# A change to a kernel

A Trainium2 kernel in raw Bass for eight cores. Each change is traced through the code before it is run; then its result is given, and at the end why.

## The inputs

From the reference program:

~~~python
kernel_name = 'mk_seq_preln_d1_jaxref_1024_a084f7'
def setup_inputs(seed: int = 0):
    np.random.seed(seed)
    _w = jnp.asarray
    def _L0_attn_setup():
        import jax, jax.numpy as jnp
        import numpy as np
        D_MODEL = 1024
        NUM_HEADS = 16
        OMEGA_0 = 30.0
        D_K = D_MODEL // NUM_HEADS
        def _siren_uniform(key, shape, fan_in, omega_0=OMEGA_0):
            bound = np.sqrt(6.0 / fan_in) / omega_0
            return jax.random.uniform(key, shape, minval=-bound, maxval=bound, dtype=jnp.float32)
        key = jax.random.key(seed)
        ks = jax.random.split(key, 9)
        B, S = (2, 2048)
        x = jax.random.normal(ks[0], (B, S, D_MODEL), dtype=jnp.float32)
        Wq = _siren_uniform(ks[1], (D_MODEL, D_MODEL), D_MODEL)
        bq = _siren_uniform(ks[2], (D_MODEL,), D_MODEL)
        Wk = _siren_uniform(ks[3], (D_MODEL, D_MODEL), D_MODEL)
        bk = _siren_uniform(ks[4], (D_MODEL,), D_MODEL)
        Wv = _siren_uniform(ks[5], (D_MODEL, D_MODEL), D_MODEL)
        bv = _siren_uniform(ks[6], (D_MODEL,), D_MODEL)
        Wo = _siren_uniform(ks[7], (D_MODEL, D_MODEL), D_MODEL)
        bo = _siren_uniform(ks[8], (D_MODEL,), D_MODEL)
        return {'x': x, 'Wq': Wq, 'bq': bq, 'Wk': Wk, 'bk': bk, 'Wv': Wv, 'bv': bv, 'Wo': Wo, 'bo': bo}
    _L0_attn_in = _L0_attn_setup()
    def _L0_ffn_setup():
        import jax, jax.numpy as jnp
        import numpy as np
        def _bitlinear(x, w_latent):
            scale = jax.lax.stop_gradient(jnp.clip(jnp.mean(jnp.abs(w_latent), axis=1, keepdims=True), 1e-05, None))
            tern = jnp.clip(jnp.round(w_latent / scale), -1.0, 1.0)
            w = w_latent + jax.lax.stop_gradient(tern - w_latent)
            return x @ (w * scale).T
        key = jax.random.key(seed)
        ks = jax.random.split(key, 6)
        dim, hidden, rank = (1024, 4096, 16)
        B, S = (4, 4096)
        x = jax.random.normal(ks[0], (B, S, dim), dtype=jnp.float32)
        w_fc = 0.02 * jax.random.normal(ks[1], (hidden, dim), dtype=jnp.float32)
        w_proj = 0.02 * jax.random.normal(ks[2], (dim, hidden), dtype=jnp.float32)
        u = 0.02 * jax.random.normal(ks[3], (hidden, rank), dtype=jnp.float32)
        v = 0.02 * jax.random.normal(ks[4], (rank, dim), dtype=jnp.float32)
        fast_b = jax.random.normal(ks[5], (rank, rank), dtype=jnp.float32)
        gate = jnp.float32(0.05)
        return {'x': x, 'fast_b': fast_b, 'w_fc': w_fc, 'w_proj': w_proj, 'u': u, 'v': v, 'gate': gate}
    _L0_ffn_in = _L0_ffn_setup()
    _d = {
        "L0_attn_x": _L0_attn_in["x"],
        "L0_attn_Wq": _L0_attn_in["Wq"],
        "L0_attn_bq": _L0_attn_in["bq"],
        "L0_attn_Wk": _L0_attn_in["Wk"],
        "L0_attn_bk": _L0_attn_in["bk"],
        "L0_attn_Wv": _L0_attn_in["Wv"],
        "L0_attn_bv": _L0_attn_in["bv"],
        "L0_attn_Wo": _L0_attn_in["Wo"],
        "L0_attn_bo": _L0_attn_in["bo"],
        "L0_ffn_fast_b": _L0_ffn_in["fast_b"],
        "L0_ffn_w_fc": _L0_ffn_in["w_fc"],
        "L0_ffn_w_proj": _L0_ffn_in["w_proj"],
        "L0_ffn_u": _L0_ffn_in["u"],
        "L0_ffn_v": _L0_ffn_in["v"],
        "L0_ffn_gate": _L0_ffn_in["gate"],
    }
    _x0 = _d["L0_attn_x"]
    _d["L0_attn_x"] = jax.random.normal(jax.random.fold_in(jax.random.key(seed), 1), (4, 4096, 1024), dtype=_x0.dtype)
    del _x0
    return _d
~~~

## The kernel

This version passes the check below. Parts that the changes do not touch are left out, as marked.

~~~python
import numpy as np
import concourse.bass as bass
import concourse.mybir as mybir
from concourse.bass_utils import run_bass_kernel_spmd
F32 = mybir.dt.float32
F16 = mybir.dt.float16
BF16 = mybir.dt.bfloat16
AF = mybir.ActivationFunctionType
ALU = mybir.AluOpType
AX = mybir.AxisListType
D, T, FF = 1024, 2048, 4096
ZS = 30.0 / 8.0
# ... lines 13 to 15 left out
LCA = 65.0
# ... lines 17 to 23 stand in the diff
def group(g):
# ... lines 25 to 34 left out
    return g - qk_before(g)
# ... lines 36 to 45 stand in the diff
def build_nc():
# ... lines 47 to 49 left out
    def dscr(name, shape, dt):
        return nc.dram_tensor(name, shape, dt, kind="Internal").ap()
    x_h = (din("x_own", [T, D]), din("x_oth", [T, D]))
    xT_h = (din("xT_own", [D, T]), din("xT_oth", [D, T]))
    wT_h = (din("wqT", [D, D]), din("wkT", [D, D]), din("wvT", [D, D]), din("woT", [D, D]))
    bq_h, bk_h = din("bq", [128, 8]), din("bk", [128, 8])
    bv_h, bo_h = din("bv", [128, D]), din("bo", [128, D])
    wfc_h, wfcT_h = din("wfc", [FF, D]), din("wfcT", [D, FF])
    wpj_h, wpjT_h = din("wproj", [D, FF]), din("wprojT", [FF, D])
# ... lines 59 to 71 stand in the diff
    B0 = 16512
    def at(name, off, shape, dt):
        return nc.alloc_sbuf_tensor_at(name, shape, dt, offset=B0 + off).ap()
    def ring(name, off, n, cols, dt, size):
        return [at(f"{name}{i}", off + i * cols * size, [128, cols], dt) for i in range(n)]
    W = ring("W", 0, 3, 8192, F32, 4)
    XP = ring("XP", 98304, 2, 8192, F16, 2)
    XT = ring("XT", 131072, 3, 2048, F32, 4)
    XTOK = ring("XTOK", 155648, 2, 1024, F32, 4)
    BC = at("BC", 163840, [128, 1024], F32)
    TQ = ring("TQ", 167936, 2, 512, F32, 4)
    HL = ring("HL", 172032, 3, 1024, F16, 2)
# ... lines 84 to 111 stand in the diff
    XVS = at("XVS", 18432, [128, 512], BF16)
    U = at("U", 20480, [128, FF], BF16)
    TPJ = (ring("TPJa", 28672, 2, 1024, BF16, 2) + ring("TPJb", 49152, 30, 1024, BF16, 2))
    R2 = at("R2", 143360, [128, 32768], BF16)
    pos = [208896]
    def small(name, cols, dt=F32, size=4):
        ap = at(name, pos[0], [128, cols], dt)
        pos[0] += (cols * size + 31) // 32 * 32
        return ap
    fv = small("fv", 896, BF16, 2)
    idn = small("idn", 128, BF16, 2)
    sfc_m, sfc, sfc2, rfc = (small(n, 32) for n in ("sfc_m", "sfc", "sfc2", "rfc"))
# ... lines 124 to 138 stand in the diff
    wbnd = lambda i: wk[:, 4 + i:5 + i]
    lom = lambda i: wk[:, 8 + i:9 + i]
    sig = lambda i: wk[:, 12 + i:13 + i]
    alpha = lambda i: wk[:, 16 + i:17 + i]
    wtmp = lambda i: wk[:, 20 + i:21 + i]
# ... lines 144 to 160 left out
    def o_t(pc, part, a, n):
        c = (2 * pc + part) * 2048 + a
# ... lines 163 to 165 left out
        return X2T[slot][:, c:c + 512]
# ... lines 167 to 175 stand in the diff
    sem = nc.alloc_semaphore
    s_small, s_bv, s_v = sem("s_small"), sem("s_bv"), sem("s_v")
# ... lines 178 to 189 stand in the diff
    s_x1 = [sem(f"s_x1_{i}") for i in range(2)]
    s_hlst = [sem(f"s_hlst{i}") for i in range(3)]
    s_vst = [sem(f"s_vst{i}") for i in range(2)]
    s_tst = [sem(f"s_tst{i}") for i in range(2)]
    s_x1st = [sem(f"s_x1st{i}") for i in range(3)]
# ... lines 195 to 201 left out
    s_mx, s_mxp, s_wsc = sem("s_mx"), sem("s_mxp"), sem("s_wsc")
# ... lines 203 to 208 stand in the diff
    s_wo, s_xbb, s_wev = sem("s_wo"), sem("s_xbb"), sem("s_wev")
    s_mv2, s_sd2, s_nm2 = sem("s_mv2"), sem("s_sd2"), sem("s_nm2")
    s_xn2, s_hi2, s_lo2 = sem("s_xn2"), sem("s_hi2"), sem("s_lo2")
    s_trh, s_trl, s_trhe, s_trle = sem("s_trh"), sem("s_trl"), sem("s_trhe"), sem("s_trle")
# ... lines 213 to 216 left out
    with nc.Block() as block:
        @block.sync
        def _(sp):
# ... lines 220 to 225 left out
            def load_xT(b, hf):
# ... lines 227 to 229 left out
                src = xT_h[b // 4][hf * 512:(hf + 1) * 512, (b % 4) * 512:(b % 4 + 1) * 512]
                sp.dma_start(out=XT[q % 3].rearrange("p (c t) -> p c t", t=512),
                             in_=src.rearrange("(c p) t -> p c t", p=128)).then_inc(s_xT[q % 3], 16)
            def load_w(i):
                for p in range(4):
                    src = wT_h[i][p * 256:(p + 1) * 256, :]
                    sp.dma_start(out=W[i % 3][:, p * 2048:(p + 1) * 2048]
                                 .rearrange("p (c e) -> p c e", e=1024),
                                 in_=src.rearrange("(c p) e -> p c e", p=128)).then_inc(s_wl[i][p], 16)
# ... lines 239 to 261 stand in the diff
                             in_=VHL[vt % 2].rearrange("p (c e) -> p c e", e=256)
# ... lines 263 to 265 left out
            sp.dma_start(out=gate, in_=gate_h).then_inc(s_small, 16)
# ... lines 267 to 271 left out
            load_xtok(0, 3)
# ... lines 273 to 279 stand in the diff
                for b in range(1, 8):
# ... lines 281 to 289 left out
                        load_xtok(b, 3)
# ... lines 291 to 380 stand in the diff
                    sp.wait_ge(s_x1st[tt % 3], 16 * (tt // 3))
                sp.dma_start(out=XB[tt % 3], in_=x_h[0][tt * 128:(tt + 1) * 128, :]
                             ).then_inc(s_xb[tt % 3], 16)
            def load_tfc(ci):
                if ci >= 2:
                    sp.wait_ge(s_fc, 4 * (ci - 1))
                k = ci % 8
                sp.dma_start(out=TFC[ci % 2].rearrange("p (c f) -> p c f", f=512),
                             in_=tfc_d[:, k * 512:(k + 1) * 512].rearrange("(c p) f -> p c f", p=128)
                             ).then_inc(s_tfc[ci % 2], 16)
            sp.wait_ge(s_pv, 896)
# ... lines 392 to 394 left out
            load_tfc(0)
# ... lines 396 to 407 stand in the diff
                    sp.wait_ge(s_trle, 4 * b + 4)
# ... lines 409 to 433 stand in the diff
                    sp.dma_start(out=X2T[(nb + 1) % 2], in_=x2_d[nb - 1]).then_inc(s_x2ld[(nb + 1) % 2], 16)
                for t in range(4):
                    n = 4 * nb + t
                    sp.wait_ge(s_pjf, 2 * n + 2)
                    r = ORDER[nb] * 512 + t * 128
# ... lines 439 to 444 left out
        def _(pe):
# ... lines 446 to 466 left out
            for g in range(NG):
                b, kind, j = group(g)
                if g == 2:
                    pe.wait_ge(s_v, 16)
# ... lines 471 to 477 stand in the diff
                    stats_rows(b + 1)
# ... lines 479 to 510 left out
            pe.wait_ge(s_fv, 1)
# ... lines 512 to 529 stand in the diff
                u, kt = s // 32, s % 32
# ... lines 531 to 552 stand in the diff
                pe.wait_ge(s_hi2, tt + 1)
                if tt > 0:
                    pe.wait_ge(s_trhe, tt)
                for dc in range(8):
                    x = slice(dc * 128, (dc + 1) * 128)
                    last = pe.transpose(PS[4].bitcast(BF16)[:, x], H2[tt % 2][:, x], idn)
                last.then_inc(s_trh, 1)
# ... lines 560 to 584 left out
            for nb in range(4):
# ... lines 586 to 601 left out
                for f in range(32):
                    c = 32 * nb + f
                    ci = c // 4
# ... lines 605 to 612 left out
                    if f == 0:
                        pe.wait_ge(s_xvs, nb + 1)
                        if nb == 0:
                            pe.wait_ge(s_u, 16)
                    pe.matmul(PS[c % 3], lhsT=U[0:112, f * 128:(f + 1) * 128], rhs=XVS[0:112, :],
                              start=False, stop=True).then_inc(s_fc, 1)
# ... lines 619 to 625 stand in the diff
                    n = 8 * nb + t
# ... lines 627 to 629 left out
                    for f in range(32):
                        if t == 0:
                            pe.wait_ge(s_r2lo, 32 * nb + f + 1)
# ... lines 633 to 638 left out
        def _(ve):
# ... lines 640 to 719 left out
            def fv_task():
# ... lines 721 to 725 left out
                ve.drain()
                for o in (0, 32, 64):
                    ve.tensor_copy(out=o3[:, :, o:o + 16], in_=f3)
# ... lines 729 to 747 stand in the diff
                ve.wait_ge(s_qkt, n + 1)
                if n >= 3:
                    ve.wait_ge(s_hlst[n % 3], 32 * (n // 3))
                h, l = HL[n % 3][:, 0:512], HL[n % 3][:, 512:1024]
                if kind == "q":
                    ve.tensor_scalar(h, TQ[n % 2], 1.0 / LAM, 0.0, ALU.mult, ALU.add)
                else:
                    ve.tensor_copy(out=h, in_=TQ[n % 2])
                ve.drain()
                ve.scalar_tensor_tensor(l, h, -LCA if kind == "q" else -CA, TQ[n % 2],
                                        ALU.mult, ALU.add).then_inc(s_hl, 1)
# ... lines 759 to 783 left out
            for i in range(NG):
# ... lines 785 to 801 left out
                if b < 7:
# ... lines 803 to 808 left out
                    if 6 <= r <= 13:
# ... lines 810 to 824 stand in the diff
                ve.tensor_copy(out=o_t(pc, 0, qt * 512, 512), in_=TA)
# ... lines 826 to 838 stand in the diff
                    w = 2 * tt + eh
# ... lines 840 to 843 left out
                    ve.scalar_tensor_tensor(x, PS[w % 4], gam, x, ALU.mult, ALU.add).then_inc(s_wev, 1)
# ... lines 845 to 857 left out
            def tr_lo(tt):
                slot = tt // 4 % 2
                x = slice((tt % 4) * 128, (tt % 4 + 1) * 128)
                ve.wait_ge(s_trl, tt + 1)
# ... lines 862 to 866 left out
# ... lines 867 to 872 stand in the diff
            def r2_lo(c):
                nb, f = c // 32, c % 32
                ve.wait_ge(s_r2hi, c + 1)
                ve.tensor_tensor(r2(1, f), RT[c % 3], r2(0, f), ALU.subtract).then_inc(s_r2lo, 1)
            ve.wait_ge(s_spj, 16)
            for nb in range(4):
# ... lines 879 to 881 left out
                for f in range(32):
                    c = 32 * nb + f
                    ve.wait_ge(s_rt, c + 1)
                    ve.scalar_tensor_tensor(RT[c % 3], PS[c % 3], 0.0, RT[c % 3],
                                            ALU.max, ALU.mult).then_inc(s_fcf, 1)
                    if f > 0:
# ... lines 888 to 893 stand in the diff
                    tt, eh = 4 * nb + t // 2, t % 2
                    p = PS[3 + n % 3]
                    ve.wait_ge(s_pj, n + 1)
                    ve.tensor_tensor(p, p, SPJ[:, eh * 512:(eh + 1) * 512], ALU.mult)
# ... lines 898 to 903 left out
        def _(ac):
# ... lines 905 to 908 left out
            def ln_h(b, dc):
# ... lines 910 to 912 left out
                ac.activation(out=xp_h(b, dc), in_=xt(b, dc), func=AF.Identity,
                              scale=1.0).then_inc(s_xh, 1)
            def conv(c):
# ... lines 916 to 918 left out
                if c >= 2:
                    ac.wait_ge(s_wc, c - 1)
                ac.activation(out=TC[c % 2], in_=w_f32(i, dc, eh), func=AF.Identity,
                              scale=lom(i)).then_inc(s_t1, 1)
            def bc_rows(b):
                ac.wait_ge(s_bcp, b + 1)
                if b > 0:
# ... lines 926 to 935 stand in the diff
# ... lines 936 to 938 left out
            for i in range(NG):
# ... lines 940 to 958 left out
                if b < 7:
# ... lines 960 to 962 left out
                    if r == 3:
# ... lines 964 to 978 stand in the diff
                ac.wait_ge(s_trh, tt + 1)
# ... lines 980 to 982 left out
                ac.activation(out=o, in_=PS[4].bitcast(BF16).rearrange("p (c t) -> p c t", t=128),
                              func=AF.Identity, scale=1.0).then_inc(s_trhe, 1)
            for tt in range(16):
                x = slice(tt, tt + 1)
                ac.wait_ge(s_mv2, tt + 1)
                ac.activation(out=sd2[:, x], in_=mv2[:, 2 * tt + 1:2 * tt + 2], func=AF.Sqrt, bias=eps,
                              scale=1.0).then_inc(s_sd2, 1)
# ... lines 990 to 994 left out
                ac.activation(out=XN[tt % 2], in_=XB[tt % 3], func=AF.Identity, bias=nm2[:, x],
                              scale=rr2[:, x]).then_inc(s_xn2, 1)
# ... lines 997 to 1026 left out
        def _(gp):
# ... lines 1028 to 1045 left out
            for i in range(NG):
# ... lines 1047 to 1053 left out
                if kind == "v":
                    n = v_before(i)
# ... lines 1056 to 1080 stand in the diff
                    gp.wait_ge(s_trl, tt - 1)
                gp.tensor_tensor(L2[tt % 2], XN[tt % 2], H2[tt % 2], ALU.subtract).then_inc(s_lo2, 1)
            gp.wait_ge(s_bo, 16)
            for tt in range(16):
                gp.wait_ge(s_xb[tt % 3], 16 * (tt // 3 + 1))
                gp.tensor_tensor(XB[tt % 3], XB[tt % 3], BO, ALU.add).then_inc(s_xbb, 1)
# ... lines 1087 to 1129 left out
~~~

## The check

Each version is built for the chip and then run in the instruction-level simulator with its race detector on. The run must end, and the outputs must be finite and agree with the reference within bounds. A version can fail by a data race, a semaphore race, a deadlock, NaN or inf, wrong values, a read of memory that it has not written, or a refusal by the build. The simulator fills memory that was never written with NaN and refuses most reads of bytes that still belong to an earlier tile.

## Change 1, to the kernel above

~~~diff
--- before.py
+++ after.py
@@ -17,7 +17,8 @@
 KF = 65.0 / 64.0
 RND = 12582912.0
 NG = 160
-NT = 68
+NT = 72
+NP = 64
 SQK, SV = 96, 64
 def g0(b):
     return 24 * b if b < 4 else 96 + 16 * (b - 4)
@@ -36,10 +37,20 @@
 def ln_slot(b):
     return g0(b - 1) + (8 if b == 1 else 0)
 def nat_slot(n):
-    return 20 + 2 * n
+    return 10 + 2 * n
+def sc_slot(k):
+    return nat_slot(4 * k + 3) + 1
+def task_slot(j):
+    return 25 + j
+PJ = [(f, e) for f in range(31, 21, -1) for e in range(2)]
+PJ += [(f, e) for f in (0, 1, 18, 19, 20, 21, 16, 17, *range(2, 16)) for e in range(2)]
+def pj_wo(tt):
+    return 20 * tt // 16
+def pj_fc(f):
+    return 20 + 44 * f // 32
 CONV = {0: (8, 12), 1: (12, 16), 5: (16, 20), 6: (20, 24), 7: (24, 26), 8: (26, 28), 9: (28, 30),
         10: (30, 32), 11: (32, 35), 12: (35, 38), 13: (38, 42), 14: (42, 45), 15: (45, 48)}
-CONV.update({94 + q: (48 + q, 49 + q) for q in range(16)})
+CONV.update({98 + q: (48 + q, 49 + q) for q in range(16)})
 WMAX = {1: (1, 0), 2: (1, 2), 7: (2, 0), 8: (2, 2), 88: (3, 0), 89: (3, 2)}
 WSC = {4: 1, 10: 2, 91: 3}
 ORDER = (2, 3, 0, 1)
@@ -59,13 +70,13 @@
     uT_h, v_h = din("uT4", [128, FF]), din("v", [16, D])
     fbT_h, gate_h = din("fbT", [16, 16]), din("gate", [128, 1])
     out_h = nc.dram_tensor("out", [T, D], F32, kind="ExternalOutput").ap()
-    rs_d = dscr("rs_d", [5, 1024], F32)
+    rs_d = dscr("rs_d", [8, 512], F32)
+    rp_d = dscr("rp_d", [1, D], F32)
     spj_d = dscr("spj_d", [1, D], F32)
-    k_d = dscr("k_d", [16, 128, 4096], F16)
-    q_d = dscr("q_d", [16, 128, T], F16)
+    k_d = dscr("k_d", [8, 128, 2, 4096], F16)
+    q_d = dscr("q_d", [8, 128, 2, T], F16)
     v_d = dscr("v_d", [8, 128, 32, 256], BF16)
     tfc_d = dscr("tfc_d", [D, FF], BF16)
-    tpj_d = dscr("tpj_d", [FF, D], BF16)
     u_d = dscr("u_d", [128, FF], BF16)
     x1_d = dscr("x1_d", [T, D], F32)
     x2_d = [dscr(f"x2_d{b}", [128, 8192], BF16) for b in range(2)]
@@ -84,28 +95,31 @@
     TV = ring("TV", 178176, 2, 512, F32, 4)
     VHL = ring("VHL", 182272, 2, 2048, BF16, 2)
     TC = ring("TC", 190464, 2, 512, F32, 4)
-    NAT = ring("NAT", 194560, 2, 1024, F32, 4)
-    idnf = at("idnf", 202752, [128, 128], F32)
-    FT = at("FT", 203264, [128, 128], F32)
-    ONES = at("ONES", 203776, [128, 128], F32)
+    TO = ring("TO", 194560, 2, 512, BF16, 2)
+    RB = ring("RB", 196608, 2, 512, F32, 4)
+    NAT = at("NAT", 200704, [128, 1024], F32)
+    FT = at("FT", 196608, [128, 128], F32)
+    ONES = at("ONES", 182272, [128, 128], F32)
     BV = at("BV", 204800, [128, 1024], F32)
-    KS = [ring(f"KS{s}_", 32768 + 40960 * s, 2, 4096, F16, 2) for s in range(2)]
-    VS = [at(f"VS{s}", 49152 + 40960 * s, [128, 8192], BF16) for s in range(2)]
-    QS = [ring(f"QS{s}_", 65536 + 40960 * s, 2, 2048, F16, 2) for s in range(2)]
-    SIN = ring("SIN", 114688, 4, 1024, F32, 4)
-    LO = ring("LO", 131072, 4, 1024, BF16, 2)
+    KS = [at(f"KS{s}", 32768 + 32768 * s, [128, 8192], F16) for s in range(2)]
+    VS = [at(f"VS{s}", 49152 + 32768 * s, [128, 8192], BF16) for s in range(2)]
+    QS = ring("QS", 98304, 2, 1024, F16, 2)
+    SIN = ring("SIN", 102400, 3, 2048, F32, 4)
+    LO = ring("LO", 126976, 3, 2048, BF16, 2)
     TA = at("TA", 139264, [128, 512], F32)
     O = at("O", 143360, [128, 32768], F16)
-    TW = ring("TW", 192512, 2, 1024, F32, 4)
-    TO = ring("TO", 200704, 2, 1024, BF16, 2)
-    RB = at("RB", 204800, [128, 1024], F32)
+    NATP = ring("NATP", 200704, 2, 1024, F32, 4)
     XB = ring("XB", 49152, 3, 1024, F32, 4)
     XN = ring("XN", 61440, 2, 1024, F32, 4)
     H2 = ring("H2_", 69632, 2, 1024, BF16, 2)
     L2 = ring("L2_", 73728, 2, 1024, BF16, 2)
     BO = at("BO", 77824, [128, 1024], F32)
     X2T = ring("X2T", 110592, 2, 8192, BF16, 2)
+    PW1 = ring("PW1_", 81920, 2, 512, F32, 4)
+    PR1 = at("PR1", 86016, [128, 1024], F32)
     TFC = ring("TFC", 32768, 2, 4096, BF16, 2)
+    PW2 = ring("PW2_", 0, 2, 512, F32, 4)
+    PR2 = at("PR2", 4096, [128, 1024], F32)
     X1 = ring("X1_", 0, 2, 1024, F32, 4)
     SPJ = at("SPJ", 8192, [128, 1024], F32)
     RT = ring("RT", 12288, 3, 512, F32, 4)
@@ -124,15 +138,16 @@
     spj_p, spj = small("spj_p", 32), small("spj", 16)
     bqk = small("bqk", 16)
     beta = small("beta", 16)
-    mv, st, sd = small("mv", 8), small("st", 8), small("sd", 4)
+    mv, st, misc = small("mv", 8), small("st", 8), small("misc", 8)
+    sd, eps, gate = misc[:, 0:4], misc[:, 4:5], misc[:, 5:6]
     bst = small("bst", 24)
     mxp, mx2 = small("mxp", 16), small("mx2", 8)
-    wk = small("wk", 48)
-    eps = small("eps", 1)
-    gate = small("gate_s", 1)
+    wk = small("wk", 40)
     fbT = small("fbT_s", 16)
-    mv2, sd2, rr2, nm2 = small("mv2", 32), small("sd2", 16), small("rr2", 16), small("nm2", 16)
-    assert pos[0] <= 212856
+    mv2 = at("mv2", pos[0], [128, 32], F32)
+    sd2, rr2, nm2 = ring("st2_", pos[0] + 128, 3, 16, F32, 4)
+    idnf = small("idnf", 128)
+    assert pos[0] <= 212864, pos[0]
     PSA = nc.alloc_psum_tensor("psa", [128, 4096], F32).ap()
     PS = [PSA[:, i * 512:(i + 1) * 512] for i in range(8)]
     wmax = lambda i: wk[:, i:i + 1]
@@ -167,9 +182,11 @@
     def r2(hl, fcx):
         c = (2 * fcx + hl) * 512
         return R2[:, c:c + 512]
+    def sin_hi2(m):
+        return SIN[m % 3].bitcast(BF16).rearrange("p (n two) -> p n two", two=2)[:, :, 1]
     def sin_hi(s, hh):
-        v = SIN[s % 4].bitcast(BF16).rearrange("p (n two) -> p n two", two=2)
-        return v[:, hh * 512:(hh + 1) * 512, 1] if hh < 2 else v[:, :, 1]
+        c = (s % 2) * 1024 + hh * 512
+        return sin_hi2(s // 2)[:, c:c + 512]
     def v_st(s, kt, hl, hh):
         c = kt * 256 + hl * 128 + hh * 64
         return VS[s][:, c:c + 64]
@@ -178,12 +195,15 @@
     s_xtok = [sem(f"s_xtok{i}") for i in range(2)]
     s_xT = [sem(f"s_xT{i}") for i in range(3)]
     s_wl = [[sem(f"s_wl{i}_{p}") for p in range(4)] for i in range(4)]
-    s_nat = [sem(f"s_nat{i}") for i in range(2)]
-    s_rsst, s_spjst, s_rb = sem("s_rsst"), sem("s_spjst"), sem("s_rb")
+    s_nat, s_rsst, s_rpst = sem("s_nat"), sem("s_rsst"), sem("s_rpst")
+    s_natp = [sem(f"s_natp{i}") for i in range(2)]
+    s_rb = [sem(f"s_rb{i}") for i in range(2)]
+    s_pw = [sem(f"s_pw{i}") for i in range(2)]
+    s_pr = sem("s_pr")
     s_w = [sem(f"s_w{i}") for i in range(2)]
     s_kv = [[sem(f"s_kv{s}_{i}") for i in range(4)] for s in range(2)]
-    s_q = [[sem(f"s_q{s}_{i}") for i in range(2)] for s in range(2)]
-    s_bo, s_tpj, s_u, s_spj = sem("s_bo"), sem("s_tpj"), sem("s_u"), sem("s_spj")
+    s_q = [sem(f"s_q{i}") for i in range(2)]
+    s_bo, s_u, s_spj = sem("s_bo"), sem("s_u"), sem("s_spj")
     s_xb = [sem(f"s_xb{i}") for i in range(3)]
     s_tfc = [sem(f"s_tfc{i}") for i in range(2)]
     s_x2ld = [sem(f"s_x2ld{i}") for i in range(2)]
@@ -203,6 +223,7 @@
     s_t1, s_wh, s_wc = sem("s_t1"), sem("s_wh"), sem("s_wc")
     s_bcp, s_bc = sem("s_bcp"), sem("s_bc")
     s_abs, s_rs, s_tk = sem("s_abs"), sem("s_rs"), sem("s_tk")
+    s_absp, s_rp, s_tpk = sem("s_absp"), sem("s_rp"), sem("s_tpk")
     s_fvp, s_fv = sem("s_fvp"), sem("s_fv")
     s_z, s_sin, s_lo, s_pv = sem("s_z"), sem("s_sin"), sem("s_lo"), sem("s_pv")
     s_oev, s_o = sem("s_oev"), sem("s_o")
@@ -239,23 +260,45 @@
             def load_nat(n):
                 if n == 0:
                     sp.wait_ge(s_fvp, 1)
-                if n >= 2:
-                    sp.wait_ge(s_abs, n - 1)
-                if n < 32:
-                    src = wfc_h[n * 128:(n + 1) * 128, :]
                 else:
-                    r, c = (n - 32) // 4, (n - 32) % 4
-                    src = wpj_h[r * 128:(r + 1) * 128, c * 1024:(c + 1) * 1024]
-                sp.dma_start(out=NAT[n % 2], in_=src).then_inc(s_nat[n % 2], 16)
+                    sp.wait_ge(s_abs, n)
+                sp.dma_start(out=NAT, in_=wfc_h[n * 128:(n + 1) * 128, :]).then_inc(s_nat, 16)
+            def store_scale(k):
+                sp.wait_ge(s_rs, k + 1)
+                sp.dma_start(out=rs_d[k:k + 1, :].rearrange("o (c p) -> p (o c)", p=128),
+                             in_=rfc[:, 4 * k:4 * k + 4],
+                             allow_slow_non_contiguous=True).then_inc(s_rsst, 16)
+            def load_rb(k):
+                sp.wait_ge(s_rsst, 16 * (k + 1))
+                if k == 0:
+                    sp.wait_ge(s_fv, 1)
+                if k >= 2:
+                    sp.wait_ge(s_tk, 9 * (k - 1))
+                sp.dma_start(out=RB[k % 2],
+                             in_=rs_d[k:k + 1, :].to_broadcast([128, 512])).then_inc(s_rb[k % 2], 16)
+            def load_task(j):
+                if j < 2:
+                    sp.wait_ge(s_wc, 47 + j)
+                else:
+                    sp.wait_ge(s_tk, j - 1)
+                k, i = j // 9, j % 9
+                src = (wfcT_h[i * 128:(i + 1) * 128, k * 512:(k + 1) * 512] if i < 8
+                       else uT_h[:, k * 512:(k + 1) * 512])
+                sp.dma_start(out=TC[j % 2], in_=src).then_inc(s_w[j % 2], 16)
+            def store_task(j):
+                sp.wait_ge(s_tk, j + 1)
+                k, i = j // 9, j % 9
+                dst = (tfc_d[i * 128:(i + 1) * 128, k * 512:(k + 1) * 512] if i < 8
+                       else u_d[:, k * 512:(k + 1) * 512])
+                sp.dma_start(out=dst, in_=TO[j % 2]).then_inc(s_tst[j % 2], 16)
             def store_qk(g):
                 b, kind, j = group(g)
                 n = qk_before(g)
                 sp.wait_ge(s_hl, n + 1)
                 dst, c = (q_d, b * 512) if kind == "q" else (k_d, b * 512)
-                for part in range(2):
-                    d = dst[2 * j:2 * j + 2, part * 64:(part + 1) * 64, c:c + 512]
-                    sp.dma_start(out=d, in_=HL[n % 3][:, part * 512:(part + 1) * 512]
-                                 ).then_inc(s_hlst[n % 3], 16)
+                sp.dma_start(out=dst[j, :, :, c:c + 512],
+                             in_=HL[n % 3].rearrange("p (k t) -> p k t", t=512)
+                             ).then_inc(s_hlst[n % 3], 16)
             def store_v(vt):
                 sp.wait_ge(s_vlo, 2 * vt + 2)
                 sp.dma_start(out=v_d[:, :, vt, :].rearrange("c p e -> p c e"),
@@ -273,7 +316,7 @@
             load_xT(0, 0)
             load_xT(0, 1)
             sp.dma_start(out=BV, in_=bv_h).then_inc(s_bv, 16)
-            sp.dma_start(out=NAT[0][0:16, :], in_=v_h).then_inc(s_v, 16)
+            sp.dma_start(out=NAT[0:16, :], in_=v_h).then_inc(s_v, 16)
             load_w(1)
             load_w(2)
             for i in range(NG + 4):
@@ -291,90 +334,86 @@
                 if i == 82:
                     sp.wait_ge(s_mm, 80)
                     load_w(3)
-                if i == nat_slot(31) + 4:
-                    sp.wait_ge(s_rs, 1)
-                    for k in range(4):
-                        sp.dma_start(out=rs_d[k:k + 1, :].rearrange("o (c p) -> p (o c)", p=128),
-                                     in_=rfc[:, 8 * k:8 * k + 8],
-                                     allow_slow_non_contiguous=True).then_inc(s_rsst, 16)
-                if i == nat_slot(63) + 4:
-                    sp.wait_ge(s_rs, 2)
-                    for src, dst in ((spj[:, 0:8], spj_d), (spj[:, 8:16], rs_d[4:5, :])):
-                        sp.dma_start(out=dst.rearrange("o (c p) -> p (o c)", p=128), in_=src,
-                                     allow_slow_non_contiguous=True).then_inc(s_rsst, 16)
-                for n in range(64):
-                    if i == nat_slot(n) - 2:
-                        load_nat(n)
+                for j in range(NT):
+                    if i == task_slot(j) - 1:
+                        load_task(j)
+                for k in range(8):
+                    if i == sc_slot(k) + 1:
+                        store_scale(k)
+                    if i == sc_slot(k) + 6:
+                        load_rb(k)
                 if 1 <= i <= NG and group(i - 1)[1] != "v":
                     store_qk(i - 1)
                 if 2 <= i <= NG + 1 and group(i - 2)[1] == "v" and v_before(i - 2) % 2 == 1:
                     store_v(v_before(i - 2) // 2)
+                for j in range(NT):
+                    if i == task_slot(j) + 1:
+                        store_task(j)
+                for n in range(32):
+                    if i == nat_slot(n) - 1:
+                        load_nat(n)
             for r in range(3):
-                sp.wait_ge(s_hlst[r], 1024)
+                sp.wait_ge(s_hlst[r], 512)
             for r in range(2):
                 sp.wait_ge(s_vst[r], 256)
-            sp.wait_ge(s_rsst, 96)
-            sp.wait_ge(s_abs, 64)
+                sp.wait_ge(s_tst[r], 16 * 36)
+            sp.wait_ge(s_abs, 32)
             sp.wait_ge(s_wc, 64)
             sp.wait_ge(s_mm, NG)
-            def load_rb(k):
-                if k > 0:
-                    sp.wait_ge(s_tk, 9 * k)
-                sp.dma_start(out=RB, in_=rs_d[k:k + 1, :].to_broadcast([128, 1024])).then_inc(s_rb, 16)
-            def load_task(j):
+            def load_q(u):
+                if u >= 2:
+                    sp.wait_ge(s_z, 32 * (u - 1))
+                for part in range(2):
+                    src = q_d[u // 4, :, part, (u % 4) * 512:(u % 4 + 1) * 512]
+                    sp.dma_start(out=QS[u % 2][part * 64:(part + 1) * 64, :]
+                                 .rearrange("p (h t) -> p h t", t=512),
+                                 in_=src.rearrange("(h p) t -> p h t", p=64)).then_inc(s_q[u % 2], 16)
+            def load_kv(pc, p):
+                s = pc % 2
+                for part in range(2):
+                    src = k_d[pc, :, part, p * 1024:(p + 1) * 1024]
+                    dst = KS[s][part * 64:(part + 1) * 64, :].rearrange("p (h t) -> p h t", t=4096)
+                    sp.dma_start(out=dst[:, :, p * 1024:(p + 1) * 1024],
+                                 in_=src.rearrange("(h p) t -> p h t", p=64)).then_inc(s_kv[s][p], 16)
+                sp.dma_start(out=VS[s][:, p * 2048:(p + 1) * 2048],
+                             in_=v_d[pc, :, p * 8:(p + 1) * 8, :].rearrange("p k e -> p (k e)")
+                             ).then_inc(s_kv[s][p], 16)
+            def load_natp(n):
+                if n >= 2:
+                    sp.wait_ge(s_absp, n - 1)
+                r, c = n // 4, n % 4
+                sp.dma_start(out=NATP[n % 2], in_=wpj_h[r * 128:(r + 1) * 128, c * 1024:(c + 1) * 1024]
+                             ).then_inc(s_natp[n % 2], 16)
+            load_q(0)
+            for p in range(4):
+                load_kv(0, p)
+            load_q(1)
+            for u in range(32):
+                pc, qt = u // 4, u % 4
+                if pc < 7:
+                    if qt == 0 and pc >= 1:
+                        sp.wait_ge(s_pv, 128 * pc)
+                    load_kv(pc + 1, qt)
+                if u < 16:
+                    load_natp(2 * u)
+                    load_natp(2 * u + 1)
+                if u >= 2 and u - 2 + 2 < 32:
+                    load_q(u)
+                if u == 17:
+                    sp.wait_ge(s_rp, 1)
+                    for src, dst in ((spj[:, 0:8], spj_d), (spj[:, 8:16], rp_d)):
+                        sp.dma_start(out=dst.rearrange("o (c p) -> p (o c)", p=128), in_=src,
+                                     allow_slow_non_contiguous=True).then_inc(s_rpst, 16)
+            sp.wait_ge(s_rpst, 32)
+            def load_pr(dst):
+                sp.dma_start(out=dst, in_=rp_d.to_broadcast([128, 1024])).then_inc(s_pr, 16)
+            def load_pj(j):
+                f, e = PJ[j]
                 if j >= 2:
-                    sp.wait_ge(s_tk, j - 1)
-                if j < 36:
-                    k, i = j // 9, j % 9
-                    src = (wfcT_h[i * 128:(i + 1) * 128, k * 1024:(k + 1) * 1024] if i < 8
-                           else uT_h[:, k * 1024:(k + 1) * 1024])
-                else:
-                    src = wpjT_h[(j - 36) * 128:(j - 35) * 128, :]
-                sp.dma_start(out=TW[j % 2], in_=src).then_inc(s_w[j % 2], 16)
-            def store_task(j):
-                sp.wait_ge(s_tk, j + 1)
-                if j < 36:
-                    k, i = j // 9, j % 9
-                    dst = (tfc_d[i * 128:(i + 1) * 128, k * 1024:(k + 1) * 1024] if i < 8
-                           else u_d[:, k * 1024:(k + 1) * 1024])
-                else:
-                    dst = tpj_d[(j - 36) * 128:(j - 35) * 128, :]
-                sp.dma_start(out=dst, in_=TO[j % 2]).then_inc(s_tst[j % 2], 16)
-            def load_pair(pc):
-                s = pc % 2
-                if pc >= 2:
-                    sp.wait_ge(s_pv, 128 * (pc - 1))
-                for hh in range(2):
-                    sp.dma_start(out=QS[s][hh][:, 0:512],
-                                 in_=q_d[2 * pc + hh, :, 0:512]).then_inc(s_q[s][0], 16)
-                for p in range(4):
-                    for hh in range(2):
-                        sp.dma_start(out=KS[s][hh][:, p * 1024:(p + 1) * 1024],
-                                     in_=k_d[2 * pc + hh, :, p * 1024:(p + 1) * 1024]
-                                     ).then_inc(s_kv[s][p], 16)
-                    sp.dma_start(out=VS[s][:, p * 2048:(p + 1) * 2048],
-                                 in_=v_d[pc, :, p * 8:(p + 1) * 8, :].rearrange("p k e -> p (k e)")
-                                 ).then_inc(s_kv[s][p], 16)
-                for hh in range(2):
-                    sp.dma_start(out=QS[s][hh][:, 512:2048],
-                                 in_=q_d[2 * pc + hh, :, 512:2048]).then_inc(s_q[s][1], 16)
-            load_pair(0)
-            load_pair(1)
-            load_rb(0)
-            load_task(0)
-            load_task(1)
-            for j in range(NT):
-                store_task(j)
-                if j + 1 < NT and (j + 1 in (9, 18, 27, 36)):
-                    load_rb((j + 1) // 9)
-                if j + 2 < NT:
-                    load_task(j + 2)
-                if j in (17, 34, 51):
-                    load_pair(2 + (j - 17) // 17)
-            for pc in range(5, 8):
-                load_pair(pc)
-            for r in range(2):
-                sp.wait_ge(s_tst[r], 16 * 34)
+                    sp.wait_ge(s_tpk, j - 1)
+                buf = PW1 if j < 20 else PW2
+                sp.dma_start(out=buf[j % 2], in_=wpjT_h[f * 128:(f + 1) * 128, e * 512:(e + 1) * 512]
+                             ).then_inc(s_pw[j % 2], 16)
             def load_xb(tt):
                 if tt >= 3:
                     sp.wait_ge(s_xn2, tt - 2)
@@ -396,12 +435,17 @@
             load_tfc(1)
             sp.wait_ge(s_pv, 1024)
             sp.dma_start(out=BO, in_=bo_h).then_inc(s_bo, 16)
+            load_pr(PR1)
+            load_pj(0)
+            load_pj(1)
             for tt in range(16):
                 sp.wait_ge(s_wev, 2 * tt + 2)
                 sp.dma_start(out=x1_d[tt * 128:(tt + 1) * 128, :], in_=XB[tt % 3]
                              ).then_inc(s_x1st[tt % 3], 16)
                 if tt + 3 < 16:
                     load_xb(tt + 3)
+                for j in range(pj_wo(tt) + 2, min(pj_wo(tt + 1) + 2, 20)):
+                    load_pj(j)
                 if tt in (8, 12):
                     b = tt // 4 - 2
                     sp.wait_ge(s_trhe, 4 * b + 4)
@@ -409,25 +453,29 @@
                     sp.dma_start(out=x2_d[b], in_=X2T[b]).then_inc(s_x2st[b], 16)
             sp.wait_ge(s_wo, 32)
             sp.dma_start(out=U, in_=u_d).then_inc(s_u, 16)
+            load_pr(PR2)
+            load_pj(20)
+            load_pj(21)
             sp.dma_start(out=SPJ, in_=spj_d.to_broadcast([128, 1024])).then_inc(s_spj, 16)
-            for r in range(3):
-                sp.wait_ge(s_x1st[r], 16 * (6 if r == 0 else 5))
-            sp.wait_ge(s_lo2, 16)
-            sp.wait_ge(s_trh, 16)
-            sp.wait_ge(s_trl, 16)
-            for f in range(32):
-                sp.dma_start(out=TPJ[f], in_=tpj_d[f * 128:(f + 1) * 128, :]).then_inc(s_tpj, 16)
             def load_x1(n):
                 nb, t = n // 4, n % 4
                 r = ORDER[nb] * 512 + t * 128
                 if n >= 2:
                     sp.wait_ge(s_out[n % 2], 16 * (n // 2))
                 sp.dma_start(out=X1[n % 2], in_=x1_d[r:r + 128, :]).then_inc(s_x1[n % 2], 16)
-            load_x1(0)
-            load_x1(1)
             for nb in range(4):
                 for ci in range(8 * nb + 2, min(8 * nb + 10, 32)):
+                    if nb == 0 and ci < 9:
+                        for j in range(pj_fc(4 * (ci - 2)) + 2, min(pj_fc(4 * (ci - 1)) + 2, NP)):
+                            load_pj(j)
+                    if nb == 0 and ci == 9:
+                        for j in range(pj_fc(28) + 2, NP):
+                            load_pj(j)
                     load_tfc(ci)
+                if nb == 0:
+                    sp.wait_ge(s_tpk, NP)
+                    load_x1(0)
+                    load_x1(1)
                 if nb in (1, 2):
                     sp.wait_ge(s_x2st[nb - 1], 16)
                     sp.wait_ge(s_fc, 32 * nb)
@@ -471,7 +519,7 @@
                     pe.wait_ge(s_wsc, 1)
                     for dc in range(8):
                         last = pe.matmul(PS[5][:, dc * 16:(dc + 1) * 16],
-                                         lhsT=NAT[0][0:16, dc * 128:(dc + 1) * 128],
+                                         lhsT=NAT[0:16, dc * 128:(dc + 1) * 128],
                                          rhs=fbT[0:16, :], start=True, stop=True)
                     last.then_inc(s_fvp, 1)
                 if b < 7 and g == ln_slot(b + 1) + 4:
@@ -512,18 +560,16 @@
             def scores(s):
                 u, kt = s // 32, s % 32
                 pc, qt = u // 4, u % 4
-                if qt == 0 and kt == 0:
-                    pe.wait_ge(s_q[pc % 2][0], 32 * (pc // 2 + 1))
+                if kt == 0:
+                    pe.wait_ge(s_q[u % 2], 32 * (u // 2 + 1))
                 if qt == 0 and kt % 8 == 0:
                     pe.wait_ge(s_kv[pc % 2][kt // 8], 48 * (pc // 2 + 1))
-                if qt == 1 and kt == 0:
-                    pe.wait_ge(s_q[pc % 2][1], 32 * (pc // 2 + 1))
                 if s >= 3:
                     pe.wait_ge(s_sin, s - 2)
                 for hh in range(2):
                     last = pe.matmul(PS[2 * (s % 3) + hh],
-                                     lhsT=KS[pc % 2][hh][:, kt * 128:(kt + 1) * 128],
-                                     rhs=QS[pc % 2][hh][:, qt * 512:(qt + 1) * 512],
+                                     lhsT=KS[pc % 2][:, hh * 4096 + kt * 128:hh * 4096 + (kt + 1) * 128],
+                                     rhs=QS[u % 2][:, hh * 512:(hh + 1) * 512],
                                      start=True, stop=True)
                 last.then_inc(s_z, 1)
             def values(s):
@@ -531,22 +577,23 @@
                 pc = u // 4
                 if kt == 0 and u >= 2:
                     pe.wait_ge(s_oev, u - 1)
-                pe.wait_ge(s_lo, s + 1)
+                pe.wait_ge(s_lo, s // 2 + 1)
                 bank = PS[6 + u % 2]
                 for i, (hl, lo) in enumerate(((0, 0), (1, 0), (0, 1))):
                     for hh in range(2):
-                        rhs = LO[s % 4][:, hh * 512:(hh + 1) * 512] if lo else sin_hi(s, hh)
+                        c = (s % 2) * 1024 + hh * 512
+                        rhs = LO[s // 2 % 3][:, c:c + 512] if lo else sin_hi(s, hh)
                         last = pe.matmul(bank[hh * 64:(hh + 1) * 64, :], lhsT=v_st(pc % 2, kt, hl, hh),
                                          rhs=rhs, start=(kt == 0 and i == 0), stop=(kt == 31 and i == 2),
                                          tile_position=(0, 64 * hh))
                 last.then_inc(s_pv, 1)
-            for m in range(513):
+            for m in range(514):
                 if m < 512:
                     scores(2 * m)
                     scores(2 * m + 1)
-                if m > 0:
-                    values(2 * m - 2)
-                    values(2 * m - 1)
+                if m > 1:
+                    values(2 * m - 4)
+                    values(2 * m - 3)
             pe.wait_ge(s_sin, 1024)
             pe.wait_ge(s_idn, 1)
             def transposes(tt):
@@ -619,7 +666,7 @@
                     if nb == 0 and f in (3, 6):
                         transposes(13 + f // 3)
                 if nb == 0:
-                    pe.wait_ge(s_tpj, 512)
+                    pe.wait_ge(s_tpk, NP)
                     pe.wait_ge(s_trhe, 16)
                     pe.wait_ge(s_trle, 16)
                 for t in range(8):
@@ -729,19 +776,50 @@
                 ve.drain()
                 ve.tensor_tensor(o3[:, :, 96:112], f3, o3[:, :, 0:16], ALU.subtract).then_inc(s_fv, 1)
                 ve.drain()
-            def scales_fc():
-                ve.wait_ge(s_abs, 32)
-                ve.tensor_scalar(sfc, sfc_m, 1e-5, 0.0, ALU.max, ALU.add)
-                ve.drain()
-                ve.reciprocal(rfc, sfc).then_inc(s_rs, 1)
-                ve.tensor_tensor(sfc2, sfc, sfc, ALU.mult)
+            def scales_fc(k):
+                x = slice(4 * k, 4 * k + 4)
+                ve.wait_ge(s_abs, 4 * k + 4)
+                ve.tensor_scalar(sfc[:, x], sfc_m[:, x], 1e-5, 0.0, ALU.max, ALU.add)
+                ve.drain()
+                ve.reciprocal(rfc[:, x], sfc[:, x]).then_inc(s_rs, 1)
+                ve.tensor_tensor(sfc2[:, x], sfc[:, x], sfc[:, x], ALU.mult)
             def scales_pj():
-                ve.wait_ge(s_abs, 64)
+                ve.wait_ge(s_absp, 32)
                 ve.tensor_reduce(spj[:, 0:8], spj_p.rearrange("p (r c) -> p r c", c=4), AX.X, ALU.add)
                 ve.drain()
                 ve.tensor_scalar(spj[:, 0:8], spj[:, 0:8], 1e-5, 0.0, ALU.max, ALU.add)
                 ve.drain()
-                ve.reciprocal(spj[:, 8:16], spj[:, 0:8]).then_inc(s_rs, 1)
+                ve.reciprocal(spj[:, 8:16], spj[:, 0:8]).then_inc(s_rp, 1)
+            def task(j):
+                k = j // 9
+                if j % 9 == 0:
+                    ve.wait_ge(s_rb[k % 2], 16 * (k // 2 + 1))
+                ve.wait_ge(s_w[j % 2], 16 * (j // 2 + 1))
+                ve.tensor_tensor(TC[j % 2], TC[j % 2], RB[k % 2], ALU.mult)
+                if j >= 2:
+                    ve.wait_ge(s_tst[j % 2], 16 * (j // 2))
+                ve.drain()
+                if j % 9 == 8:
+                    ve.tensor_copy(out=TO[j % 2], in_=TC[j % 2])
+                    ve.drain()
+                    ve.tensor_tensor(TO[j % 2][64:80, :], TC[j % 2][64:80, :], TO[j % 2][64:80, :],
+                                     ALU.subtract).then_inc(s_tk, 1)
+                else:
+                    ve.tensor_scalar(TO[j % 2], TC[j % 2], RND, -RND, ALU.add, ALU.add)
+                    ve.drain()
+                    ve.tensor_scalar(TO[j % 2], TO[j % 2], -1.0, 1.0, ALU.max, ALU.min).then_inc(s_tk, 1)
+            def pj_task(j):
+                f, e = PJ[j]
+                w, r = (PW1, PR1) if j < 20 else (PW2, PR2)
+                o = TPJ[f][:, e * 512:(e + 1) * 512]
+                if j in (0, 20):
+                    ve.wait_ge(s_pr, 16 if j == 0 else 32)
+                ve.wait_ge(s_pw[j % 2], 16 * (j // 2 + 1))
+                ve.tensor_tensor(w[j % 2], w[j % 2], r[:, e * 512:(e + 1) * 512], ALU.mult)
+                ve.drain()
+                ve.tensor_scalar(o, w[j % 2], RND, -RND, ALU.add, ALU.add)
+                ve.drain()
+                ve.tensor_scalar(o, o, -1.0, 1.0, ALU.max, ALU.min).then_inc(s_tpk, 1)
             def evict_qk(g):
                 n = qk_before(g)
                 kind = group(g)[1]
@@ -810,15 +888,14 @@
                         ln_x2(b + 1, r - 6)
                     if 5 <= r <= 12:
                         ln_mul(b + 1, r - 5)
-                if i == nat_slot(31) + 2:
-                    scales_fc()
-                if i == nat_slot(63) + 2:
-                    scales_pj()
+                for k in range(8):
+                    if i == sc_slot(k):
+                        scales_fc(k)
+                for j in range(NT):
+                    if i == task_slot(j):
+                        task(j)
             def o_evict(u):
                 pc, qt = u // 4, u % 4
-                if u == 24:
-                    ve.wait_ge(s_tst[0], 16 * 34)
-                    ve.wait_ge(s_tst[1], 16 * 34)
                 ve.wait_ge(s_pv, 32 * (u + 1))
                 ve.tensor_scalar(TA, PS[6 + u % 2], 2.0 ** -12, None, ALU.mult).then_inc(s_oev, 1)
                 ve.drain()
@@ -826,13 +903,15 @@
                 ve.drain()
                 ve.scalar_tensor_tensor(o_t(pc, 1, qt * 512, 512), o_t(pc, 0, qt * 512, 512), -CA, TA,
                                         ALU.mult, ALU.add).then_inc(s_o, 1)
-            for s in range(1024):
-                ve.wait_ge(s_sin, s + 1)
-                if s >= 4:
-                    ve.wait_ge(s_pv, s - 3)
-                ve.tensor_tensor(LO[s % 4], SIN[s % 4], sin_hi(s, 2), ALU.subtract).then_inc(s_lo, 1)
-                if s % 32 == 4 and s > 32:
-                    o_evict(s // 32 - 1)
+            for m in range(512):
+                ve.wait_ge(s_sin, 2 * m + 2)
+                if m >= 3:
+                    ve.wait_ge(s_pv, 2 * m - 4)
+                ve.tensor_tensor(LO[m % 3], SIN[m % 3], sin_hi2(m), ALU.subtract).then_inc(s_lo, 1)
+                if m % 16 == 2 and m > 16:
+                    o_evict(m // 16 - 1)
+                if m == 16 * 16 + 8:
+                    scales_pj()
             o_evict(31)
             def wo_evict(tt):
                 for eh in range(2):
@@ -867,6 +946,8 @@
             for tt in range(16):
                 wo_evict(tt)
                 ln2_row(tt)
+                for j in range(pj_wo(tt), pj_wo(tt + 1)):
+                    pj_task(j)
                 if tt >= 3:
                     tr_lo(tt - 3)
             tr_lo(13)
@@ -888,6 +969,14 @@
                         r2_lo(c - 1)
                     if nb == 0 and f in (3, 6):
                         tr_lo(13 + f // 3)
+                    if nb == 0 and f == 7:
+                        for r in range(3):
+                            ve.wait_ge(s_x1st[r], 16 * (6 if r == 0 else 5))
+                        ve.wait_ge(s_lo2, 16)
+                        ve.wait_ge(s_trh, 16)
+                    if nb == 0:
+                        for j in range(pj_fc(f), pj_fc(f + 1)):
+                            pj_task(j)
                 r2_lo(32 * nb + 31)
                 for t in range(8):
                     n = 8 * nb + t
@@ -926,10 +1015,13 @@
                     ac.wait_ge(s_xn, 8 * b)
                 ac.activation(out=BC, in_=PSA[:, 3072:4096], func=AF.Identity, scale=1.0).then_inc(s_bc, 1)
             def abs_sum(n):
-                ac.wait_ge(s_nat[n % 2], 16 * (n // 2 + 1))
-                acc = sfc_m[:, n:n + 1] if n < 32 else spj_p[:, n - 32:n - 31]
-                ac.activation(out=NAT[n % 2], in_=NAT[n % 2], func=AF.Abs, scale=1.0 / (D if n < 32 else FF),
-                              accum_out=acc).then_inc(s_abs, 1)
+                ac.wait_ge(s_nat, 16 * (n + 1))
+                ac.activation(out=NAT, in_=NAT, func=AF.Abs, scale=1.0 / D,
+                              accum_out=sfc_m[:, n:n + 1]).then_inc(s_abs, 1)
+            def abs_sum_p(n):
+                ac.wait_ge(s_natp[n % 2], 16 * (n // 2 + 1))
+                ac.activation(out=NATP[n % 2], in_=NATP[n % 2], func=AF.Abs, scale=1.0 / FF,
+                              accum_out=spj_p[:, n:n + 1]).then_inc(s_absp, 1)
             ln_sqrt(0)
             bc_rows(0)
             for dc in range(8):
@@ -964,15 +1056,18 @@
                         bc_rows(b + 1)
                     if 5 <= r <= 12:
                         ln_h(b + 1, r - 5)
-                for n in range(64):
+                for n in range(32):
                     if i == nat_slot(n):
                         abs_sum(n)
             for s in range(1024):
                 ac.wait_ge(s_z, s + 1)
-                if s >= 4:
-                    ac.wait_ge(s_pv, s - 3)
-                ac.activation(out=SIN[s % 4], in_=PSA[:, (s % 3) * 1024:(s % 3 + 1) * 1024], func=AF.Sin,
+                if s >= 6:
+                    ac.wait_ge(s_pv, s - 5)
+                ac.activation(out=SIN[s // 2 % 3][:, (s % 2) * 1024:(s % 2 + 1) * 1024],
+                              in_=PSA[:, (s % 3) * 1024:(s % 3 + 1) * 1024], func=AF.Sin,
                               scale=zsc).then_inc(s_sin, 1)
+                if s < 512 and s % 16 == 8:
+                    abs_sum_p(s // 16)
             def tr_hi(tt):
                 slot = tt // 4 % 2
                 x = slice((tt % 4) * 128, (tt % 4 + 1) * 128)
@@ -1056,25 +1151,6 @@
                     gp.wait_ge(s_vhi, n + 1)
                     gp.tensor_tensor(vhl(n // 2, n % 2, 1), TV[n % 2].rearrange("p (c e) -> p c e", e=128),
                                      vhl(n // 2, n % 2, 0), ALU.subtract).then_inc(s_vlo, 1)
-            def task(j):
-                if j in (0, 9, 18, 27, 36):
-                    gp.wait_ge(s_rb, 16 * (j // 9 + 1))
-                gp.wait_ge(s_w[j % 2], 16 * (j // 2 + 1))
-                gp.tensor_tensor(TW[j % 2], TW[j % 2], RB, ALU.mult)
-                if j >= 2:
-                    gp.wait_ge(s_tst[j % 2], 16 * (j // 2))
-                gp.drain()
-                if j < 36 and j % 9 == 8:
-                    gp.tensor_copy(out=TO[j % 2], in_=TW[j % 2])
-                    gp.drain()
-                    gp.tensor_tensor(TO[j % 2][64:80, :], TW[j % 2][64:80, :], TO[j % 2][64:80, :],
-                                     ALU.subtract).then_inc(s_tk, 1)
-                else:
-                    gp.tensor_scalar(TO[j % 2], TW[j % 2], RND, -RND, ALU.add, ALU.add)
-                    gp.drain()
-                    gp.tensor_scalar(TO[j % 2], TO[j % 2], -1.0, 1.0, ALU.max, ALU.min).then_inc(s_tk, 1)
-            for j in range(NT):
-                task(j)
             def lo2(tt):
                 gp.wait_ge(s_hi2, tt + 1)
                 if tt >= 2:
~~~

### Trace

1. The diff, hunk by hunk.
- Constants: `NT` 68→72, `NP` 64, new slot functions, `PJ` order, `CONV` keys 94+q→98+q.
- DRAM: `rs_d` to [8,512], `rp_d` new, `k_d`/`q_d` to [8,128,2,·], `tpj_d` gone.
- SBUF: `TO`, `RB`, `NAT`, `FT`, `ONES` moved; `KS`, `QS`, `SIN`, `LO` reshaped; `NATP`, `PW1`, `PR1`, `PW2`, `PR2` new.
- Small tiles: `misc` holds `sd`, `eps`, `gate`; `wk` 48→40; `mv2`, `sd2`, `rr2`, `nm2` laid over `idnf`.
- Views `sin_hi2`, `sin_hi`; semaphores `s_nat`, `s_natp`, `s_rpst`, `s_rb`, `s_pw`, `s_pr`, `s_q`, `s_absp`, `s_rp`, `s_tpk`.
- SP: `load_nat`, `store_scale`, `load_rb`, `load_task`, `store_task`, `store_qk`, the end-of-phase waits, `load_q`, `load_kv`, `load_natp`, `load_pj`, `load_x1`.
- PE: `NAT` operand, scores, values two pairs late, final `s_tpk` wait.
- VE: `scales_fc(k)`, `task`, `pj_task`, paired `LO`, new calls in the loops.
- ACT: `abs_sum`, `abs_sum_p`, `SIN` ring of three pairs. GpSimd: `task` removed.

2. Small-tile space, since the limit is near. From 208896: `fv` 1792, `idn` 256, four `sfc` tiles 512 → 211456. `spj_p` 128, `spj` 64 → 211648. `bqk`, `beta` 128 → 211776. `mv`, `st`, `misc` 96 → 211872. `bst` 96 → 211968. `mxp` 64, `mx2` 32 → 212064. `wk` 160 → 212224. `fbT` 64 → 212288. `idnf` 512 → 212800. The assert asks ≤ 212864, and 16512 + 212864 = 229376 = 224 KiB. It fits. The overlay `mv2` (128 bytes) plus three 64-byte tiles ends at 212608, inside `idnf`. Any column of `wk` past 24 is sliced only in left-out lines.

3. Moved projection-phase buffers. `TC` ends at 194560, `TO` at 196608, `RB` at 200704, `NAT` at 204800, `BV` at 208896: adjacent, no overlap. `FT` lies on `RB[0]`. Can the first `RB` load hit a live `FT`? `load_rb(0)` has `sp.wait_ge(s_fv, 1)`, and the last printed instruction of `fv_task` carries that increment. `ONES` lies on `VHL[0]`; its readers are in left-out lines, so nothing is concluded there.

4. `NAT` as one buffer: the load of n waits `s_abs` ≥ n, and `abs_sum(n)` waits `s_nat` ≥ 16(n+1). For n = 0 the load waits `s_fvp`, after PE read `v` from it. One DMA is in flight per count, so the totals 16, 32, …, 512 are unambiguous.

5. `store_qk`. Before, `for part in range(2)` issued two DMAs, each `.then_inc(s_hlst[n % 3], 16)`: 32 per stored tile. Now there is one DMA:
`sp.dma_start(out=dst[j, :, :, c:c + 512], in_=HL[n % 3].rearrange("p (k t) -> p k t", t=512)).then_inc(s_hlst[n % 3], 16)`.
Shapes: destination [128,2,512], source [128,2,512]; they agree. Each tile now adds 16. The end wait follows suit: `sp.wait_ge(s_hlst[r], 512)`, and `SQK` 96 tiles / 3 slots = 32 tiles × 16 = 512.

6. Does every reader of `s_hlst` follow the new unit? The VE reader is `evict_qk`. The diff hunk ends at its first lines, `n = qk_before(g)` and `kind = group(g)[1]`. The following lines are printed in the base and no later hunk touches them:
`if n >= 3: ve.wait_ge(s_hlst[n % 3], 32 * (n // 3))`.
By hand: n = 0, 1, 2 skip the wait and increment `s_hl` to 1, 2, 3. SP stores them, and `s_hlst[0]`, `[1]`, `[2]` reach 16 each. At n = 3 VE waits for `s_hlst[0]` ≥ 32 × 1 = 32. Only tile 0 has been stored from slot 0, so the value is 16.

7. Can anything raise slot 0 to 32? The next increment on `s_hlst[0]` is the store of n = 3, which begins with `sp.wait_ge(s_hl, n + 1)`, that is `s_hl` ≥ 4. The fourth `s_hl` increment rides on the `scalar_tensor_tensor` after VE's wait in `evict_qk` for n = 3. VE waits on SP's DMA, and SP waits on VE. The Trainium skill's DMA page says a DMA's completion brings its semaphore up by the full 16, whatever the number of engines used, so the single DMA gives no more than its 16. No other printed line increments `s_hlst`.
A middle trip agrees: n = 48 would need 512, while 16 earlier stores give 256. The last, n = 95, would need 992 against 496. The cycle is closed on every schedule and is met at the fourth q/k tile.

8. The remaining places, briefly. `load_task(0)` waits `s_wc` 47; the shifted `CONV` keys begin at 98, while tasks run in slots 25 to 96. With q = 0 the conversion's ACT wait is `s_wc` ≥ c − 1, which says nothing about `store_task`; `TC` is last read by VE's `task`, and VE is also the engine that consumes `TC` in printed order, which alone does not order ACT's write behind that read.

9. Attention. `SIN` pair m reuses slot m % 3. ACT at s = 6 waits `s_pv` ≥ 1 and at s = 7 waits ≥ 2, so each half waits for its reader three pairs back. `LO` at m = 3 waits `s_pv` ≥ 2, but slot 0 was read by values 0 and 1, which is exactly two increments. PE runs values(2m−4) and values(2m−3) after scores of pair m; at m = 2 scores 4 needs `s_sin` ≥ 2, which ACT reaches without values. No new cycle appears there.

10. `pj_task`: `load_pj(j)` waits `s_tpk` ≥ j − 1, so `PW` slot j % 2 has been consumed by task j − 2. The `PE` gate is `s_tpk` ≥ 64 = `NP`, and `PJ` has 20 + 44 = 64 entries. Counts agree.

11. Weighing. The count mismatch of steps 6 and 7 is independent of timing and falls in the first groups of the projection loop, long before attention or the new projection tasks. No build refusal is visible in the printed lines; the unseen `ONES` readers and `wk` columns remain only possibilities. The forecast is that VE stops at `s_hlst[0]` ≥ 32 with the semaphore at 16, SP stops at `s_hl` ≥ 4, and the run cannot end.

Verdict before the run: it deadlocks (chance of passing: 3 in 100).

### Result

The version deadlocked.

~~~text
DeadlockException: Deadlock detected!
simulate(): machine quiescent with 5 timeline(s) still parked — deadlock:
  Core 0: DVE waits for SP, SP waits for DVE.
  Core 0: DVE is stuck at I-20452 (EventSemaphore, just before kernel.py:831): s_hlst0 (Sem158) is 16 and must be >= 32. SP I-209 (DMACopy, kernel.py:299) would add 16, but comes 1 instruction after I-208, where SP is stuck; 30 more instructions would add to it.
  Core 0: SP is stuck at I-208 (EventSemaphore, just before kernel.py:299): s_hl (Sem176) is 3 and must be >= 4. DVE I-20455 (TensorScalarPtr, kernel.py:835) would add 1, but comes 3 instructions after I-20452, where DVE is stuck; 92 more instructions would add to it.
  Core 0: PL is stuck at I-30089 (EventSemaphore, just before kernel.py:1135): s_t1 (Sem191) is 16 and must be >= 17. ACT I-25346 (Activation, kernel.py:1010) would add 1, but comes 5 instructions after I-25341, where ACT is stuck; 47 more instructions would add to it.
  Core 0: PE is stuck at I-1686 (EventSemaphore, just before kernel.py:508): s_fv (Sem203) is 0 and must be >= 1. DVE I-20464 (TensorTensor, kernel.py:777) would add 1, but comes 12 instructions after I-20452, where DVE is stuck.
  Core 0: ACT is stuck at I-25341 (EventSemaphore, just before kernel.py:1047): s_mm (Sem174) is 5 and must be >= 6. PE I-1705 (Matmult, kernel.py:554) would add 1, but comes 19 instructions after I-1686, where PE is stuck; 154 more instructions would add to it.
~~~

## Trying a fix

Steps 6 and 7 found this: DVE stands at `s_hlst0`, 16 against 32, and SP at `s_hl`, 3 against 4. The wait needs 16 per store. Step 9 missed another cycle: `load_q(4)` follows SP's wait for `s_pv` 128, while PE, before scores(128), has only reached 124.

~~~diff
--- before.py
+++ after.py
@@ -391,4 +391,6 @@
             for u in range(32):
                 pc, qt = u // 4, u % 4
+                if u >= 2:
+                    load_q(u)
                 if pc < 7:
                     if qt == 0 and pc >= 1:
@@ -398,6 +400,4 @@
                     load_natp(2 * u)
                     load_natp(2 * u + 1)
-                if u >= 2 and u - 2 + 2 < 32:
-                    load_q(u)
                 if u == 17:
                     sp.wait_ge(s_rp, 1)
@@ -826,5 +826,5 @@
                 ve.wait_ge(s_qkt, n + 1)
                 if n >= 3:
-                    ve.wait_ge(s_hlst[n % 3], 32 * (n // 3))
+                    ve.wait_ge(s_hlst[n % 3], 16 * (n // 3))
                 h, l = HL[n % 3][:, 0:512], HL[n % 3][:, 512:1024]
                 if kind == "q":
~~~

At n = 3 the wait asks for 16, which the first store gives. With `load_q(u)` ahead of the K/V wait, PE can run the scores of unit 4 and the values up to 127, so `s_pv` reaches 128; `load_q` keeps its own `s_z` guard. The risk is what the first deadlock hid: `ONES` under `VHL[0]`, whose readers are left out, and `TC` passing from the last tasks to `conv`. Chance of passing: 66 in 100.

The patched version passed the check.

The run passes with both edits together, so it confirms the wait of 16 per store. The moved `load_q` was not tested alone, and the patched version was not run on a chip. The patch cures the fault and keeps the merged store and the late values. From u = 2 each K/V piece, and up to u = 15 the `NATP` loads, now follow the `s_z` wait. `load_q(4)` could also go late in iteration 3.

## Why change 1 failed

The deciding rule is in the code, with the statement on the Trainium skill's DMA page that a DMA is complete at its full 16: a wait must count in the unit that the stores give. In the base kernel the second DMA of each tile made `32 * (n // 3)` right.

A second rule applies to attention: a load that the next scores need must not stand behind a wait on values that PE runs after those scores. Before the change a whole pair's Q was loaded well ahead, so the next scores met no such wait. The added lateness is not what closes the cycle: with values one pair late `s_pv` would stand at 126 before scores(128), still short of 128. The per-unit `load_q(u)` behind the K/V wait closes it. No run reached this second cycle.

A chip would hang too, since the wait can never be met.

The trace in hindsight. The forecast was right. Steps 6 and 7 decided it.

Step 9 is false: "No new cycle appears there." In iteration u = 4 SP waits `s_pv` ≥ 128 before `load_q(4)`. PE at m = 64 blocks in scores(128) for that load, having run values only through 123. This deadlock was not run by itself; the patched version issues `load_q(4)` before that wait, in the same iteration.

Step 3 is false in "the last printed instruction of `fv_task`": a `ve.drain()` follows the increment.

Step 8's "VE is also the engine that consumes `TC`" rests on left-out lines for the conversions; the message shows PL waiting on `s_t1`. The check passed with the `ONES` placement and the shorter `wk` as they are, though their left-out readers stay unseen.

To carry over. When a change merges several DMAs per tile into one, recompute every wait on their semaphore, including waits on other engines in lines the diff does not touch. When values run behind scores by any distance and a load is split or moved, check that no load the next scores need sits behind a wait on values that run after those scores.
